# Rework of the pipeline's last three steps: squares, scaling and output stores split differently among VectorE, ScalarE and the sync queue

A Trainium2 kernel in raw Bass, reviewed for correctness before it was run.

## The reference

~~~python
import numpy as np
import jax
import jax.numpy as jnp
def _softmax(x, axis=-1):
    return jax.nn.softmax(x, axis=axis)
def _gelu(x):
    return jax.nn.gelu(x, approximate=True)
def _silu(x):
    return jax.nn.silu(x)
def _sigmoid(x):
    return jax.nn.sigmoid(x)
def _layernorm(x, axis=-1, eps=1e-05):
    m = jnp.mean(x, axis=axis, keepdims=True)
    v = jnp.var(x, axis=axis, keepdims=True)
    return (x - m) / jnp.sqrt(v + eps)
def _scatter_add(tgt, idx, src, axis=0):
    return tgt.at[idx].add(src)
def _segment_sum(src, seg, n):
    return jax.ops.segment_sum(src, seg, n)
kernel_name = 'mk_gnn_preln_d1_gnn_r64_00b106'
def setup_inputs(seed: int=0):
    np.random.seed(seed)
    _w = jnp.asarray
    def _rec_inputs():
        import jax
        import jax.numpy as jnp
        _gk = jax.random.key(seed)
        x = -0.0003713 + 1 * jax.random.normal(jax.random.fold_in(_gk, 1), (100000, 128), jnp.float32)
        src = jax.random.randint(jax.random.fold_in(_gk, 2), (25000,), 0, 100000, jnp.int32)
        dst = jnp.minimum((100000 * jax.random.uniform(jax.random.fold_in(_gk, 3), (25000,)) ** 2.0).astype(jnp.int32), 99999)
        _o = jnp.argsort(dst, stable=True)
        src = src[_o]
        dst = dst[_o]
        return (x, src, dst)
    x, src, dst = _rec_inputs()
    def _L0_gnn_setup():
        import jax, jax.numpy as jnp
        import numpy as np
        N = 100000
        E = 15625
        D_IN = 128
        D_OUT = 128
        key = jax.random.key(seed)
        ks = jax.random.split(key, 6)
        ego_embedding = jax.random.normal(ks[0], (N, D_IN), dtype=jnp.float32)
        norm = jax.random.uniform(ks[1], (N, 1), dtype=jnp.float32)
        src = jax.random.randint(ks[2], (E,), 0, N, dtype=jnp.int32)
        dst = jax.random.randint(ks[3], (E,), 0, N, dtype=jnp.int32)
        s = 1.0 / np.sqrt(D_IN)
        W1 = jax.random.uniform(ks[4], (D_IN, D_OUT), dtype=jnp.float32, minval=-s, maxval=s)
        W2 = jax.random.uniform(ks[5], (D_IN, D_OUT), dtype=jnp.float32, minval=-s, maxval=s)
        return {'ego_embedding': ego_embedding, 'norm': norm, 'src': src, 'dst': dst, 'W1': W1, 'W2': W2}
    _L0_gnn_all = _L0_gnn_setup()
    _L0_gnn_in = {k: v for k, v in _L0_gnn_all.items() if k in ('W1', 'W2')}
    del _L0_gnn_all
    return {'x': x, 'src': src, 'dst': dst, 'L0_gnn_W1': _L0_gnn_in['W1'], 'L0_gnn_W2': _L0_gnn_in['W2']}
def reference(x, src, dst, L0_gnn_W1, L0_gnn_W2):
    import jax
    import jax.numpy as jnp
    def _L0_gnn_ref(ego_embedding, norm, src, dst, W1, W2):
        import jax, jax.numpy as jnp
        import numpy as np
        N = 100000
        E = 15625
        D_IN = 128
        D_OUT = 128
        h_src = ego_embedding[src]
        h_dst = ego_embedding[dst]
        msg = h_src @ W1 + h_src * h_dst @ W2
        msg = msg * (norm[src] * norm[dst])
        h_N = jax.ops.segment_sum(msg, dst, num_segments=N)
        h_N = h_N + ego_embedding @ W1
        h = jnp.where(h_N >= 0, h_N, 0.2 * h_N)
        nrm = jnp.sqrt(jnp.sum(h * h, axis=1, keepdims=True))
        h = h / jnp.maximum(nrm, 1e-12)
        return h
    deg = jnp.maximum(jax.ops.segment_sum(jnp.ones(dst.shape, jnp.float32), dst, num_segments=100000), 1.0)
    deg_isqrt = deg ** (-0.5)
    h = jnp.maximum(_layernorm(x, axis=-1), 0.0)
    x = x + _L0_gnn_ref(h, deg_isqrt[:, None], src, dst, L0_gnn_W1, L0_gnn_W2)
    return x
_drawn_inputs = setup_inputs
def setup_inputs(seed=0):
    import zlib
    import numpy as np
    out = dict(_drawn_inputs(seed))
    spreads = {}
    factors = {'L0_gnn_W2': 3.703}
    for name, (base, spread) in spreads.items():
        noise = np.random.default_rng([zlib.crc32(name.encode()), seed]).standard_normal(out[name].shape)
        drawn = base * np.exp(spread * noise) if base else spread * noise
        out[name] = jnp.asarray(drawn.astype(out[name].dtype))
    for name, factor in factors.items():
        out[name] = (out[name] * factor).astype(out[name].dtype)
    return out
~~~

## The kernel before

This version passed the check below.

Parts that the change does not touch are left out, as marked.

~~~python
from contextlib import ExitStack
import numpy as np
import concourse.bass as bass
from concourse import mybir
ALU = mybir.AluOpType
ACT = mybir.ActivationFunctionType
AX = mybir.AxisListType
F32 = mybir.dt.float32
F16 = mybir.dt.float16
BF16 = mybir.dt.bfloat16
I32 = mybir.dt.int32
P = 128
D = 128
EPS = 1e-5
NORM_MIN = 1e-12
SLOPE = 0.2
TD = 16
TE = 4
TS = TD + 2 * TE
NZ = 4
NQ = TD // 4
BUFS = 4
XBUFS = 12
UN = 12
class Step:
    def __init__(self, blk, r):
        self.blk, self.r = blk, r
    def __call__(self, d=0):
        return self.blk * UN + (self.r + d)
    def buf(self, d=0, n=BUFS):
        return (self.r + d) % n
    def dma(self, d=0, per=1, n=BUFS):
        return (self.blk * (UN // n) + ((self.r + d) // n + 1)) * (16 * per)
def gnn_preln_kernel(nc, x, src, dst, W1, W2, out):
    N = x.shape[0]
    E = src.shape[0]
    CH = P * TD
    STEPS = -(-N // CH)
    G = STEPS * TE
    assert G * P >= E and D == x.shape[1]
    LASTP = (N - (STEPS - 1) * CH) // TD
    assert (STEPS - 1) * CH + LASTP * TD == N
    Q = G // 2
    QW = 2 * P
    QF = E // QW
    QR = E - QF * QW
    assert QF == Q - 1 and 0 < QR < QW
    RW = G
    RL = E - (P - 1) * RW
    assert 0 < RL <= RW and 2 * RW + TE <= 512
    BEYOND = 1 << 17
    assert N < BEYOND
    PAD = float(1 << 20)
    AHEAD = 5
    LOOPS = (STEPS - 1 - AHEAD) // UN
    srcd = nc.dram_tensor("src_rows", [Q, QW], F32).ap()
    nfd = nc.dram_tensor("same_segment", [Q, QW], BF16).ap()
    GP = G * P
    CW = 4 * P
    padded = nc.dram_tensor("padded_edges", [2, GP], I32).ap()
    sdst = nc.dram_tensor("sorted_dst", [GP + 2, 1], I32).ap()
    ssrc = nc.dram_tensor("sorted_src", [GP + 2, 1], I32).ap()
    flagd = nc.dram_tensor("late_flag", [1, 1], I32).ap()
    lated = nc.dram_tensor("edge_rows", [Q * P, 2 * D], F32).ap()
    with ExitStack() as ctx:
        def sb(name, shape, dt=F32):
            return ctx.enter_context(nc.sbuf_tensor(name, shape, dt))
        def sem(name):
            return ctx.enter_context(nc.semaphore(name))
        def sems(name, n=BUFS):
            return [sem(f"{name}{i}") for i in range(n)]
        ident = sb("ident", [P, P])
# ... lines 73 to 98 left out
        prod = sb("prod", [P, 2, TE * P])
        msg = sb("msg", [P, 2, TE * D])
        ye = sb("ye", [P, BUFS, TE * D])
        oe = sb("oe", [P, BUFS, TE, D])
        bst = sb("bst", [P, 2, TS * 3])
        mean = bst[:, :, 1::3]
        m2 = bst[:, :, 2::3]
        guard = sb("guard", [P, BUFS, TD + TE])
        spread = sb("spread", [P, 2, 2 * TE])
        bia = sb("bia", [P, 2, 2 * TE])
        ss = sb("ss", [P, BUFS, TD + TE])
        d2 = sb("d2", [P, TD + 3 * TE])
        dd = sb("dd", [P, TD + 3 * TE])
        rd = sb("rd", [P, 2, TD + 3 * TE])
        junk = sb("junk", [P, TD + TE, D], BF16)
        cjk = sb("cjk", [P, TE, RW], BF16)
        idx = sb("idx", [P, STEPS, 3, 2, 2], I32)
        idl = sb("idl", [P, Q, 2], I32)
        nd = sb("nd", [P, Q, 2])
        stage = sb("stage", [P, XBUFS, 2 * TE], I32)
        sstage = sb("sstage", [P, BUFS, TE], I32)
        lstage = sb("lstage", [P, 2, 2], I32)
        nf16 = sb("nf16", [Q, QW], BF16)
        rowi = sb("rowi", [Q, 2], I32)
        lim = sb("lim", [Q, 1])
        endc = sb("endc", [Q, 7])
# ... lines 125 to 148 left out
        pt = ctx.enter_context(nc.psum_tensor("pt", [P, 2, 512], F32))
        pu = ctx.enter_context(nc.psum_tensor("pu", [P, 2, 512], F32))
        pe_s = ctx.enter_context(nc.psum_tensor("pe_s", [P, 512], F32))
        pe_d = ctx.enter_context(nc.psum_tensor("pe_d", [P, 512], F32))
        acc = ctx.enter_context(nc.psum_tensor("acc", [P, 512], F32))
        pe_x = ctx.enter_context(nc.psum_tensor("pe_x", [P, 512], F32))
# ... lines 155 to 221 left out
        em_done = sem("em_done")
        msg_done = sem("msg_done")
        ye_done = sem("ye_done")
        t_done = sem("t_done")
        t_evac = sem("t_evac")
        m_done = sem("m_done")
        u_evac = sem("u_evac")
        y_done = sem("y_done")
        sq_done = sem("sq_done")
        ss_done = sem("ss_done")
        d2_ready = sem("d2_ready")
        dd_ready = sem("dd_ready")
        rd_ready = sem("rd_ready")
        f_done = sem("f_done")
        z_done = sem("z_done")
        late_got = sems("late_got", 2)
        late_put = sem("late_put")
        lstaged = sem("lstaged")
        def steps(eng, do, last):
            for i in range(UN):
                do(Step(0, i), i)
            with eng.Fori(1, LOOPS) as blk:
                for r in range(UN):
                    do(Step(blk, r), None)
            for i in range(LOOPS * UN, last + 1):
                do(Step(LOOPS, i - LOOPS * UN), i)
        def has(i, d):
            return i is None or 0 <= i + d < STEPS
        def whole(n):
            return [(0, n // 16 * 16), (n // 16 * 16, n)] if n % 16 else [(0, n)]
        def chunk(t, s, i, d):
            if i is not None and i + d == STEPS - 1:
                return t[(STEPS - 1) * CH:N, :].rearrange("(p t) f -> p (t f)", t=TD), whole(LASTP)
            return t[bass.ds(s(d) * CH, CH), :].rearrange("(p t) f -> p (t f)", t=TD), whole(P)
        def more(i, d):
            return 16 * (len(whole(LASTP)) - 1) if i is not None and i + d == STEPS - 1 else 0
        block = ctx.enter_context(nc.Block())
        @block.sync
        def _(sp):
            sp.dma_start(w1[:], W1).then_inc(s_w, 16)
            sp.dma_start(w2[:], W2).then_inc(s_w, 16)
            sp.wait_ge(s_filled, 1)
            flat = lambda t, a, b, q: t[a:b].rearrange("(q w) -> q w", q=q)
            for row, shift in ((0, 0), (2, 1), (3, None)):
                rows_of = flat(src, 0, QF * QW, QF) if shift is None else flat(dst, shift, QF * QW + shift, QF)
                for lo, hi in whole(QF):
                    sp.dma_start(nat[lo:hi, row, :], rows_of[lo:hi]).then_inc(s_nat, 16)
            sp.dma_start(nat[1:QF, 1, :], flat(dst, QW - 1, QF * QW - 1, QF - 1)).then_inc(s_nat, 16)
            sp.dma_start(nat[0:1, 1, 1:QW], flat(dst, 0, QW - 1, 1)).then_inc(s_nat, 16)
# ... lines 271 to 274 left out
            for a, at in ((0, 0), (1, 1)):
                for lo, hi in ((0, 112), (112, P - 1)):
                    sp.dma_start(fdp[at + lo:at + hi, a, :], flat(dst, lo * RW, hi * RW, hi - lo)).then_inc(s_fd, 16)
            sp.dma_start(fdp[P - 1:P, 0, 0:RL], flat(dst, (P - 1) * RW, E, 1)).then_inc(s_fd, 16)
            sp.dma_start(fdp[0:1, 1, 0:RL], flat(dst, (P - 1) * RW, E, 1)).then_inc(s_fd, 16)
# ... lines 280 to 292 left out
            sp.wait_ge(s_late, 1)
            sp.dma_start(flagd, fli[:]).then_inc(s_flag, 16)
            def do(s, i):
                if has(i, 0):
                    if has(i, -4):
                        sp.wait_ge(f_done, s(-3))
                    src_rows, parts = chunk(x, s, i, 0)
                    for half, loaded in enumerate((x_loaded, x_loaded2)):
                        f = slice(half * TD * D // 2, (half + 1) * TD * D // 2)
                        for lo, hi in parts:
                            sp.dma_start(xin[lo:hi, s.buf(), f], src_rows[lo:hi, f]).then_inc(loaded[s.buf()], 16)
                    sp.dma_start(
                        same[:, s.buf(), :],
                        same_flat[bass.ds(s() * (TE * P), TE * P)].rearrange("(o w) -> o w", o=1).to_broadcast([P, TE * P]),
                    ).then_inc(same_loaded[s.buf()], 16)
                if has(i, 3):
                    if has(i, -1):
                        sp.wait_ge(ge_done, s())
                    load_srow(s, 3)
                if has(i, -4):
                    sp.wait_ge(f_done, s(-3))
                    dst_rows, parts = chunk(out, s, i, -4)
                    for lo, hi in parts:
                        sp.dma_start(dst_rows[lo:hi], xo[lo:hi, s.buf(-4, 2), :]).then_inc(out_stored[s.buf(-4)], 16)
                    sp.dma_start(lated[bass.ds(s(-4) * (2 * P), 2 * P), :].rearrange("(h p) w -> p h w", h=2),
                                 oe[:, s.buf(-4), :, :].rearrange("p (h t) f -> p h (t f)", h=2)
                                 ).then_inc(late_stored[s.buf(-4)], 16)
            steps(sp, do, STEPS + 3)
            for b in range(BUFS):
                n = len(range(b, STEPS, BUFS))
                sp.wait_ge(out_stored[b], 16 * n + (more(STEPS - 1, 0) if b == (STEPS - 1) % BUFS else 0))
                sp.wait_ge(late_stored[b], 16 * n)
        @block.gpsimd
        def _(pool):
            pool.memset(ident[:], 0.0).then_inc(s_zero, 1)
            pool.iota(iotai, pattern=[[1, QW]], base=0, channel_multiplier=0)
            pool.iota(rowi[:, 0:1], pattern=[[0, 1]], base=0, channel_multiplier=1).then_inc(s_iota, 1)
            pool.wait_ge(s_zero, 1)
            pool.affine_select(out=ident[:], in_=ident[:], compare_op=ALU.not_equal, fill=1.0, base=0,
                               pattern=[[-1, P]], channel_multiplier=1).then_inc(s_ident, 1)
            pool.wait_ge(s_uflag, 1)
            unsorted = pool.value_load(ufli[:], min_val=0, max_val=1)
            with pool.If(unsorted > 0):
                pool.wait_ge(u_begin, 1)
                for a, row in enumerate((0, 3)):
                    pool.dma_start(padded[a].rearrange("(q w) -> q w", q=Q), nat[:, row, :]).then_inc(u_pad, 16)
                pool.iota(cioi, pattern=[[1, CW]], base=0, channel_multiplier=0)
                pool.iota(place, pattern=[[0, 1]], base=0, channel_multiplier=1)
# ... lines 341 to 360 left out
                def stage_group(g, b):
                    pool.tensor_copy(estage[:, b, :], ecol[:, bass.ds(g, 1), :].rearrange("p o c -> p (o c)")
                                     ).then_inc(u_staged, 1)
                def put_group(g, b, first=False, last=False):
                    if not first:
                        pool.wait_ge(u_put, g * 32)
# ... lines 367 to 392 left out
            row_limit = pool.to_reg(N - 1)
            def gather(to, rows, index, limit, done):
                pool.indirect_dma_start(out=to, out_offset=None, in_=rows,
                                        in_offset=bass.IndirectOffsetOnAxis(ap=index, axis=0),
                                        bounds_check=limit, oob_is_err=False).then_inc(done, 16)
            def scatter(rows, index, done):
                pool.indirect_dma_start(out=out, out_offset=bass.IndirectOffsetOnAxis(ap=index, axis=0),
                                        in_=rows, in_offset=None,
                                        bounds_check=row_limit, oob_is_err=False).then_inc(done, 16)
            def stage_gather(s, d):
                pool.tensor_copy(stage[:, s.buf(d, XBUFS), :],
# ... lines 404 to 409 left out
            def gather_rows(s, i, d):
                b = s.buf(d, XBUFS)
                if has(i, d - XBUFS):
                    pool.wait_ge(relu_done, s(d - XBUFS + 1))
                    pool.wait_ge(f_done, s(d - XBUFS + 1))
                after = d - XBUFS + 1
                if has(i, after):
                    used = s.buf(after, XBUFS)
                    pool.wait_ge(xs_got[used], s.dma(after, TE, XBUFS))
                    pool.wait_ge(xd_got[used], s.dma(after, TE, XBUFS))
                pool.wait_ge(staged, s(d + 1))
                if has(i, d + 1):
# ... lines 422 to 424 left out
                for k in range(TE):
                    gather(xd[:, b, k, :], x, stage[:, b, TE + k:TE + k + 1], row_limit, xd_got[b])
            stage_gather(Step(0, 0), 0)
            stage_scatter(Step(0, 0), 0)
            for i in range(AHEAD):
                gather_rows(Step(0, i), i, 0)
            def do(s, i):
                if has(i, AHEAD):
                    gather_rows(s, i, AHEAD)
                if has(i, -3):
                    b = s.buf(-3)
                    pool.wait_ge(f_done, s(-2))
                    pool.wait_ge(out_stored[b], s.dma(-3) + more(i, -3))
                    if has(i, -4):
                        pool.wait_ge(out_stored[s.buf(-4)], s.dma(-4))
                    if has(i, -6):
                        pool.wait_ge(scattered[s.buf(-6)], s.dma(-6, TE))
                    pool.wait_ge(sstaged, s(-2))
                    if has(i, -2):
                        stage_scatter(s, -2)
                    for k in range(TE):
                        scatter(oe[:, b, k, :], sstage[:, b, k:k + 1], scattered[b])
            steps(pool, do, STEPS + 2)
            for b in range(BUFS):
                n = len(range(b, STEPS, BUFS))
                pool.wait_ge(scattered[b], 16 * TE * n)
                pool.wait_ge(out_stored[b], 16 * n + (more(STEPS - 1, 0) if b == (STEPS - 1) % BUFS else 0))
                pool.wait_ge(late_stored[b], 16 * n)
            pool.wait_ge(s_flag, 16)
            late = pool.value_load(flagd, min_val=0, max_val=1)
            with pool.If(late > 0):
                def bring(q, b):
                    pool.tensor_copy(lstage[:, b, :], idl[:, bass.ds(q, 1), :].rearrange("p o h -> p (o h)")
                                     ).then_inc(lstaged, 1)
                    pool.dma_start(lrow[:, b, :], lated[bass.ds(q * P, P), :]).then_inc(late_got[b], 16)
                def put(q, b, times, first=False, last=False):
                    pool.wait_ge(late_got[b], times * 16 + 16)
                    if not first:
                        pool.wait_ge(late_put, q * 32)
                    pool.wait_ge(lstaged, q + 1)
                    if not last:
                        bring(q + 1, 1 - b)
                    for h in range(2):
# ... lines 468 to 477 left out
        def _(dve):
# ... lines 479 to 500 left out
            dve.tensor_scalar(nident[:], ident[:], -1.0, None, ALU.mult).then_inc(s_const, 1)
            dve.wait_ge(s_nat, 16 * (6 + 3 * len(whole(QF))))
            dve.scalar_tensor_tensor(flf, nat[:, 1, :], 0.0, nat[:, 0, :], ALU.add, ALU.is_gt, accum_out=ucol[:]
                                     ).then_inc(s_unsorted, 1)
# ... lines 505 to 532 left out
            with dve.If(unsorted > 0):
# ... lines 534 to 552 left out
                with dve.Fori(0, GP // CW) as c:
# ... lines 554 to 558 left out
                    with dve.Fori(0, G) as g:
                        dve.wait_ge(u_ch, c * each + g + (before + 1))
                        dve.tensor_scalar(cjunk, crowf, thr[:, bass.ds(g, 1)], None, ALU.is_lt, ALU.add,
                                          accum_out=cacc[:, bass.ds(g, 1)]).then_inc(u_ch, 1)
                    for k in range(4):
                        dve.wait_ge(u_ch, c * each + (before + 1 + G + k))
                        dve.scalar_tensor_tensor(cjunk, crowf, dcf[:, bass.ds(c * 4 + k, 1)], masks[:, k, :],
                                                 ALU.is_equal, ALU.mult, accum_out=tie[:, k:k + 1]).then_inc(u_ch, 1)
                    dve.wait_ge(u_ch, c * each + (before + 1 + G + 4))
                    dve.tensor_tensor(rank, rank, cacc, ALU.add).then_inc(u_ch, 1)
                    dve.wait_ge(u_ch, c * each + (before + 2 + G + 4))
                    dve.tensor_tensor(rank[:, bass.ds(c * 4, 4)], rank[:, bass.ds(c * 4, 4)], tie, ALU.add
                                      ).then_inc(u_ch, 1)
                dve.wait_ge(u_ch, GP // CW * each + before)
                dve.tensor_scalar(ecol[:, :, 0], rank, 1.0, None, ALU.add).then_inc(u_rank, 1)
                dve.wait_ge(u_rank, 1)
                dve.wait_ge(u_back, 112)
# ... lines 576 to 604 left out
            dve.tensor_tensor_scan(rows[0:1, 8, Q - 1::-1], rows[0:1, 7, Q - 1::-1], rows[0:1, 6, Q - 1::-1], 0.0,
                                   ALU.mult, ALU.add).then_inc(s_totalrow, 1)
            dve.wait_ge(s_totals, 1)
            chain(dve.tensor_copy(flr[:], pe_d[0:Q, 0:1]))
# ... lines 609 to 621 left out
            dve.tensor_scalar(edge[:, 0:1], first[:], -1.0, 0.5, ALU.mult, ALU.add)
            dve.tensor_scalar(edge[:, 1:2], first[:], -1.0, -0.5, ALU.mult, ALU.add).then_inc(s_first, 1)
            chain(dve.tensor_scalar(cjk[:, 0, :], fdp[:, 1, :], first[:, 0:1], None, ALU.is_equal, ALU.add, accum_out=fcarf[:]))
            dve.tensor_scalar(fcar[:, 0:1], fcarf[:], 0.5, None, ALU.mult)
# ... lines 626 to 633 left out
            s4f = s4[:].rearrange("p q h -> p (q h)")
            def count_one(s, d, half, k):
                if k == 0:
                    dve.wait_ge(lk_done, s(d) * 2 + (half + 1))
                one = dve.tensor_scalar(cjk[:, half * 2 + k, :], pe_x[:, k * RW:(k + 1) * RW],
                                        s4f[:, bass.ds(s(d) * TE + (half * 2 + k), 1)], None,
                                        ALU.is_equal, ALU.add, accum_out=cnt[:, half * 2 + k:half * 2 + k + 1])
                if k == 1:
                    one.then_inc(cnt_done, 1)
            def degrees(s, d):
                dve.wait_ge(cnt_done, s(d) * 2 + 2)
                dve.scalar_tensor_tensor(deg[:], cnt[:], 1.0, pe_x[:, 2 * RW:2 * RW + TE], ALU.max, ALU.add
                                         ).then_inc(dg_chain, 1)
            def norms_of(s, d):
                dve.wait_ge(dg_chain, s(d + 1))
                dve.tensor_tensor(spread[:, s.buf(d, 2), 0:TE], deg[:], ndf[:, bass.ds(s(d) * TE, TE)], ALU.mult
                                  ).then_inc(dg_done, 1)
            def edge_spread(s, d):
                dve.wait_ge(dg_done, s(d + 1))
                dve.wait_ge(edge_bn_done, s(d + 1))
                dve.scalar_tensor_tensor(d2[:, TD + TE:TD + 3 * TE], m2[:, s.buf(d, 2), TD:TS], EPS * D,
                                         spread[:, s.buf(d, 2), :], ALU.add, ALU.mult).then_inc(d2_ready, 1)
            def edge_bias(s, d):
                dve.scalar_tensor_tensor(bia[:, s.buf(d, 2), :], mean[:, s.buf(d, 2), TD:TS], -1.0,
# ... lines 658 to 669 left out
            def row_pair(s, d, at, rows):
                return dve.bn_stats(bst[:, s.buf(d, 2), at * 3:(at + 2) * 3], rows)
            def stats_dense(s, d, first, last, i=None):
                b = s.buf(d)
                if first == 0:
                    dve.wait_ge(x_loaded[b], s.dma(d) + more(i, d))
                for t in range(first, last, 2):
                    if t == TD // 2:
                        dve.wait_ge(x_loaded2[b], s.dma(d) + more(i, d))
                    pair = row_pair(s, d, t, xin[:, b, t * D:(t + 2) * D].rearrange("p (r f) -> p f r", r=2))
                if last == TD:
                    pair.then_inc(bn_done, 1)
            def stats_edges(s, d, k):
                e = s.buf(d, XBUFS)
                at = k % 2 * 2
                if k == 0:
                    dve.wait_ge(xs_got[e], s.dma(d, TE, XBUFS))
                if k == 2:
                    dve.wait_ge(xd_got[e], s.dma(d, TE, XBUFS))
                rows_in = (xs, xd)[k // 2]
                pair = row_pair(s, d, TD + 2 * k, rows_in[:, e, at:at + 2, :].rearrange("p r f -> p f r"))
                if k == 3:
                    pair.then_inc(edge_bn_done, 1)
            def stats_guard(s, d):
                dve.wait_ge(bn_done, s(d + 1))
                dve.tensor_scalar(guard[:, s.buf(d), 0:TD], m2[:, s.buf(d, 2), 0:TD], NORM_MIN * NORM_MIN / D,
                                  EPS * NORM_MIN * NORM_MIN, ALU.mult, ALU.add)
            def out_edges(s, first, last):
                b, e = s.buf(-2), s.buf(-2, XBUFS)
                for t in range(first, last):
                    dve.scalar_tensor_tensor(oe[:, b, t, :], ye[:, b, t * D:(t + 1) * D], rd[:, s.buf(0, 2), TD + t:TD + t + 1],
                                             xd[:, e, t, :], ALU.mult, ALU.add)
            def out_dense(s, first, last):
                b = s.buf(-2)
                for t in range(first, last):
                    f = slice(t * D, (t + 1) * D)
                    dve.scalar_tensor_tensor(xo[:, s.buf(-2, 2), f], ybuf[:, b, f], rd[:, s.buf(0, 2), t:t + 1],
                                                   xin[:, b, f], ALU.mult, ALU.add)
            def leaky_quarter(s, q):
                yq = ybuf[:, s.buf(-1), q * 512:(q + 1) * 512]
                done = dve.scalar_tensor_tensor(yq, yq, SLOPE, yq, ALU.mult, ALU.max)
                if q == 3:
                    done.then_inc(y_done, 1)
            stats_dense(Step(0, 0), 0, 0, TD, 0)
            for k in range(4):
                stats_edges(Step(0, 0), 0, k)
            edge_spread(Step(0, 0), 0)
            stats_guard(Step(0, 0), 0)
            dve.wait_ge(dd_ready, 1)
            dve.reciprocal(rd[:, 1, :], dd[:]).then_inc(rd_ready, 1)
            dve.wait_ge(rd_ready, 1)
            edge_bias(Step(0, 0), 0)
            def do(s, i):
                if has(i, -1):
                    b, h, hp = s.buf(-1), s.buf(-1, 2), s.buf(-2, 2)
                    dve.wait_ge(et_done, s())
                    dve.wait_ge(same_loaded[b], s.dma(-1))
                    if has(i, -3):
                        dve.wait_ge(em_done, s(-2))
# ... lines 729 to 743 left out
                if has(i, 2):
                    count_one(s, 2, 0, 0)
                if has(i, -1):
                    leaky_quarter(s, 1)
                if has(i, 1):
                    stats_edges(s, 1, 1)
                if has(i, 2):
                    count_one(s, 2, 0, 1)
                if has(i, 1):
                    stats_edges(s, 1, 2)
                if has(i, 1):
                    stats_edges(s, 1, 3)
                if has(i, -1):
                    leaky_quarter(s, 2)
                if has(i, -2):
                    dve.wait_ge(ss_done, s(-1))
                    norms = dve.tensor_tensor(d2[:, 0:TD + TE], ss[:, s.buf(-2), :], guard[:, s.buf(-2), :], ALU.max)
                    if not has(i, 1):
                        norms.then_inc(d2_ready, 1)
                if has(i, 1):
                    edge_spread(s, 1)
                if has(i, -1):
                    leaky_quarter(s, 3)
                if has(i, 1) and has(i, -1):
                    dve.wait_ge(t_done, s() * NQ)
                if has(i, 1):
                    stats_dense(s, 1, 0, 4, i)
                dve.wait_ge(dd_ready, s(2))
                if has(i, -1):
                    dve.wait_ge(relu_done, s())
                dve.reciprocal(rd[:, s.buf(0, 2), :], dd[:]).then_inc(rd_ready, 1)
                if has(i, 1):
                    stats_dense(s, 1, 4, 6, i)
                dve.wait_ge(rd_ready, s(2))
                if has(i, 1):
                    edge_bias(s, 1)
                if has(i, -2):
                    if has(i, -6):
                        dve.wait_ge(scattered[s.buf(-2)], s.dma(-6, TE))
                        dve.wait_ge(late_stored[s.buf(-2)], s.dma(-6))
                    if has(i, -4):
                        dve.wait_ge(out_stored[s.buf(-4)], s.dma(-4))
                if has(i, -2):
                    out_edges(s, 0, 2)
                if has(i, 1):
                    stats_dense(s, 1, 6, 8, i)
                if has(i, -2):
                    out_edges(s, 2, 4)
                if has(i, 1):
                    stats_dense(s, 1, 8, 10, i)
                if has(i, -2):
                    out_dense(s, 0, 2)
                if has(i, 1):
                    stats_dense(s, 1, 10, 12, i)
                if has(i, -2):
                    out_dense(s, 2, 4)
                if has(i, 1):
                    stats_dense(s, 1, 12, 14, i)
                if has(i, -2):
                    out_dense(s, 4, 6)
                if has(i, 1):
                    stats_dense(s, 1, 14, 16, i)
                if has(i, -2):
                    out_dense(s, 6, 8)
                if has(i, 1):
                    stats_guard(s, 1)
                if has(i, -2):
                    out_dense(s, 8, 9)
                if has(i, 2):
                    count_one(s, 2, 1, 0)
                if has(i, -2):
                    out_dense(s, 9, 10)
                if has(i, 2):
                    count_one(s, 2, 1, 1)
                if has(i, -2):
                    out_dense(s, 10, 11)
                if has(i, 2):
                    degrees(s, 2)
                if has(i, -2):
                    out_dense(s, 11, 12)
                if has(i, 2):
                    norms_of(s, 2)
                if has(i, -2):
                    b, f = s.buf(-2), slice((TD - NZ) * D, TD * D)
                    dve.wait_ge(z_done, s(-1))
                    dve.tensor_tensor(xo[:, s.buf(-2, 2), f], ybuf[:, b, f], xin[:, b, f], ALU.add).then_inc(f_done, 1)
                if has(i, -1):
                    mb = msg[:, s.buf(-1, 2), :]
                    dve.wait_ge(msg_done, s())
                    dve.scalar_tensor_tensor(ye[:, s.buf(-1), :], mb, SLOPE, mb, ALU.mult, ALU.max
                                             ).then_inc(ye_done, 1)
            steps(dve, do, STEPS + 1)
        @block.scalar
        def _(act):
            def row_signs(s, d, i=None):
                h = s.buf(d, 2)
                act.wait_ge(srow_loaded[s.buf(d)], s.dma(d))
                if i is None or i + d >= 2:
                    act.wait_ge(lk_done, s(d - 1) * 2)
                for sign in range(2):
# ... lines 844 to 850 left out
            def do(s, i):
# ... lines 852 to 856 left out
                def copy_quarter(q):
                    act.wait_ge(m_done, s() * NQ + (q + 1))
                    act.copy(ybuf[:, s.buf(), q * 512:(q + 1) * 512], pu[:, q % 2, :]).then_inc(u_evac, 1)
                def relu_rows(to, rows, scale, bias):
                    for t in range(TE):
                        last = act.activation(to[:, t, :], rows[:, t, :], ACT.Relu, bias=bias[:, t:t + 1],
                                              scale=scale[:, t:t + 1])
                    return last
                def squares(d, first, last):
                    b = s.buf(d)
                    for t in range(first, last):
                        act.activation(junk[:, t, :], ybuf[:, b, t * D:(t + 1) * D], ACT.Square,
                                       accum_out=sums[:, b, t:t + 1])
                if has(i, -1):
                    act.wait_ge(et_done, s())
                    if has(i, -3):
                        act.wait_ge(em_done, s(-2))
                        act.wait_ge(prod_done, s(-2))
                    act.copy(hdt[:, s.buf(-1, 2), :], pe_d[:]).then_inc(hdt_done, 1)
                if has(i, 0):
                    relu_quarter(0)
                if has(i, -2):
                    squares(-2, 10, 13)
                if has(i, 0):
                    relu_quarter(1)
                if has(i, -2):
                    squares(-2, 13, TD)
                if has(i, 0):
                    if has(i, -4):
                        act.wait_ge(f_done, s(-3))
                    copy_quarter(0)
                if has(i, 3):
                    row_signs(s, 3, i)
                if has(i, -2):
                    b = s.buf(-2)
                    act.wait_ge(ye_done, s(-1))
                    for t in range(TE):
                        last = act.activation(junk[:, TD + t, :], ye[:, b, t * D:(t + 1) * D], ACT.Square,
                                              accum_out=sums[:, b, TD + t:TD + t + 1])
                    last.then_inc(sq_done, 1)
                if has(i, 0):
                    relu_quarter(2)
                if has(i, -2):
                    act.wait_ge(sq_done, s(-1))
                    act.copy(ss[:, b, :], sums[:, b, :]).then_inc(ss_done, 1)
                if has(i, 0):
                    e, h, scs = s.buf(0, XBUFS), s.buf(0, 2), rd[:, s.buf(-1, 2), TD + TE:TD + 3 * TE]
                    act.wait_ge(affine_ready, s(1))
                    if has(i, -2):
                        act.wait_ge(et_done, s(-1))
                    relu_rows(hs[:, h], xs[:, e], scs[:, 0:TE], bia[:, h, 0:TE])
                act.wait_ge(d2_ready, s(2))
                act.wait_ge(rd_ready, s(1))
                act.activation(dd[:], d2[:], ACT.Sqrt).then_inc(dd_ready, 1)
                if has(i, 0):
                    copy_quarter(1)
                    relu_quarter(3)
                    relu_rows(hd[:, h], xd[:, e], scs[:, TE:2 * TE], bia[:, h, TE:2 * TE]).then_inc(relu_done, 1)
                if has(i, -1):
                    act.wait_ge(em_done, s())
                    if has(i, -3):
                        act.wait_ge(ye_done, s(-2))
                    act.copy(msg[:, s.buf(-1, 2), :], pe_m[:]).then_inc(msg_done, 1)
                if has(i, -2):
                    act.wait_ge(rd_ready, s(2))
                    for t in range(TD - NZ, TD):
                        row = ybuf[:, s.buf(-2), t * D:(t + 1) * D]
                        last = act.activation(row, row, ACT.Copy, scale=rd[:, s.buf(0, 2), t:t + 1])
                    last.then_inc(z_done, 1)
                if has(i, -1):
                    act.wait_ge(y_done, s())
                    squares(-1, 0, 3)
                if has(i, 0):
                    copy_quarter(2)
                if has(i, -1):
                    squares(-1, 3, 5)
                if has(i, 0):
                    copy_quarter(3)
                if has(i, -1):
                    squares(-1, 5, 10)
            steps(act, do, STEPS + 1)
        @block.tensor
        def _(pe):
            pe.wait_ge(s_const, 1)
            pe.wait_ge(s_unsorted, 1)
            pe.matmul(pe_x[0:1, 0:Q], ucol[:, 0:1], ident[0:Q, 0:Q], start=True, stop=True).then_inc(s_urow, 1)
            pe.wait_ge(s_endc, 1)
            for a, row in enumerate((0, 1, 3, 4)):
                for h in range(2):
                    last = pe.transpose(turned[a][:, h * P:h * P + Q], natf[:, row, h * P:(h + 1) * P], ident[0:Q, 0:Q])
            last.then_inc(s_turn, 1)
            for k, c in enumerate((0, 1, 2, 4)):
                last = pe.matmul(pe_s[0:1, k * P:k * P + Q], endc[:, c:c + 1], ident[0:Q, 0:Q], start=True, stop=True)
            last.then_inc(s_ends, 1)
# ... lines 951 to 964 left out
            pe.wait_ge(s_w, 32)
            def lookup(s, d, half, i=None):
                h = s.buf(d, 2)
                if half == 0:
# ... lines 969 to 971 left out
                if half or i is None or i + d > 0:
                    pe.wait_ge(cnt_done, s(d) * 2 + half)
                for k in range(2):
                    edges = slice((half * 2 + k) * P, (half * 2 + k + 1) * P)
# ... lines 976 to 987 left out
            def do(s, i):
# ... lines 989 to 1030 left out
                if has(i, 0):
# ... lines 1032 to 1035 left out
                    if has(i, -1):
                        pe.wait_ge(msg_done, s())
                        pe.wait_ge(hdt_done, s())
                    for t in range(TE):
# ... lines 1040 to 1044 left out
def kernel(**inputs):
# ... lines 1046 to 1049 left out
    for name in ("x", "src", "dst", "L0_gnn_W1", "L0_gnn_W2"):
        a = np.ascontiguousarray(inputs[name])
        arrays[f"in_{name}"] = a
        args.append(nc.dram_tensor(f"in_{name}", a.shape, mybir.dt.from_np(a.dtype), kind="ExternalInput").ap())
    out = nc.dram_tensor("out", arrays["in_x"].shape, F32, kind="ExternalOutput").ap()
# ... lines 1055 to 1058 left out
~~~

## The change

The change shortens the tail of the software pipeline, where no new tile's statistics are left to fill VectorE. In the last steps VectorE takes six of the sixteen row square-sums and, for two tiles, all of the dense output rows, while ScalarE gives up its row scaling there. For the final tile ScalarE scales half of the rows and VectorE the other half, and the store goes out in two halves as each becomes ready. The late-flag load is also moved ahead of the final drain waits.

~~~diff
--- before.py
+++ after.py
@@ -19,8 +19,9 @@
 TS = TD + 2 * TE
 NZ = 4
 NQ = TD // 4
 BUFS = 4
+HS = 6
 XBUFS = 12
 UN = 12
 class Step:
     def __init__(self, blk, r):
@@ -111,8 +112,9 @@
         dd = sb("dd", [P, TD + 3 * TE])
         rd = sb("rd", [P, 2, TD + 3 * TE])
         junk = sb("junk", [P, TD + TE, D], BF16)
         cjk = sb("cjk", [P, TE, RW], BF16)
+        junk2 = cjk[:].rearrange("p t w -> p (t w)")[:, 0:HS * D].rearrange("p (r f) -> p r f", r=HS)
         idx = sb("idx", [P, STEPS, 3, 2, 2], I32)
         idl = sb("idl", [P, Q, 2], I32)
         nd = sb("nd", [P, Q, 2])
         stage = sb("stage", [P, XBUFS, 2 * TE], I32)
@@ -233,8 +235,11 @@
         dd_ready = sem("dd_ready")
         rd_ready = sem("rd_ready")
         f_done = sem("f_done")
         z_done = sem("z_done")
+        half_done = sem("half_done")
+        last_done = sem("last_done")
+        dsq_done = sem("dsq_done")
         late_got = sems("late_got", 2)
         late_put = sem("late_put")
         lstaged = sem("lstaged")
         def steps(eng, do, last):
@@ -254,8 +259,10 @@
                 return t[(STEPS - 1) * CH:N, :].rearrange("(p t) f -> p (t f)", t=TD), whole(LASTP)
             return t[bass.ds(s(d) * CH, CH), :].rearrange("(p t) f -> p (t f)", t=TD), whole(P)
         def more(i, d):
             return 16 * (len(whole(LASTP)) - 1) if i is not None and i + d == STEPS - 1 else 0
+        def more_out(i, d):
+            return 16 * (2 * len(whole(LASTP)) - 1) if i is not None and i + d == STEPS - 1 else 0
         block = ctx.enter_context(nc.Block())
         @block.sync
         def _(sp):
             sp.dma_start(w1[:], W1).then_inc(s_w, 16)
@@ -308,20 +315,30 @@
                 if has(i, 3):
                     if has(i, -1):
                         sp.wait_ge(ge_done, s())
                     load_srow(s, 3)
-                if has(i, -4):
+                if i == STEPS + 3:
+                    dst_rows, parts = chunk(out, s, i, -4)
+                    for half, done in enumerate((half_done, last_done)):
+                        f = slice(half * TD * D // 2, (half + 1) * TD * D // 2)
+                        sp.wait_ge(done, 1)
+                        for lo, hi in parts:
+                            sp.dma_start(dst_rows[lo:hi, f], xo[lo:hi, s.buf(-4, 2), f]
+                                         ).then_inc(out_stored[s.buf(-4)], 16)
+                    sp.wait_ge(f_done, s(-3))
+                elif has(i, -4):
                     sp.wait_ge(f_done, s(-3))
                     dst_rows, parts = chunk(out, s, i, -4)
                     for lo, hi in parts:
                         sp.dma_start(dst_rows[lo:hi], xo[lo:hi, s.buf(-4, 2), :]).then_inc(out_stored[s.buf(-4)], 16)
+                if has(i, -4):
                     sp.dma_start(lated[bass.ds(s(-4) * (2 * P), 2 * P), :].rearrange("(h p) w -> p h w", h=2),
                                  oe[:, s.buf(-4), :, :].rearrange("p (h t) f -> p h (t f)", h=2)
                                  ).then_inc(late_stored[s.buf(-4)], 16)
             steps(sp, do, STEPS + 3)
             for b in range(BUFS):
                 n = len(range(b, STEPS, BUFS))
-                sp.wait_ge(out_stored[b], 16 * n + (more(STEPS - 1, 0) if b == (STEPS - 1) % BUFS else 0))
+                sp.wait_ge(out_stored[b], 16 * n + (more_out(STEPS - 1, 0) if b == (STEPS - 1) % BUFS else 0))
                 sp.wait_ge(late_stored[b], 16 * n)
         @block.gpsimd
         def _(pool):
             pool.memset(ident[:], 0.0).then_inc(s_zero, 1)
@@ -433,9 +450,9 @@
                     gather_rows(s, i, AHEAD)
                 if has(i, -3):
                     b = s.buf(-3)
                     pool.wait_ge(f_done, s(-2))
-                    pool.wait_ge(out_stored[b], s.dma(-3) + more(i, -3))
+                    pool.wait_ge(out_stored[b], s.dma(-3) + more_out(i, -3))
                     if has(i, -4):
                         pool.wait_ge(out_stored[s.buf(-4)], s.dma(-4))
                     if has(i, -6):
                         pool.wait_ge(scattered[s.buf(-6)], s.dma(-6, TE))
@@ -444,15 +461,15 @@
                         stage_scatter(s, -2)
                     for k in range(TE):
                         scatter(oe[:, b, k, :], sstage[:, b, k:k + 1], scattered[b])
             steps(pool, do, STEPS + 2)
+            pool.wait_ge(s_flag, 16)
+            late = pool.value_load(flagd, min_val=0, max_val=1)
             for b in range(BUFS):
                 n = len(range(b, STEPS, BUFS))
                 pool.wait_ge(scattered[b], 16 * TE * n)
-                pool.wait_ge(out_stored[b], 16 * n + (more(STEPS - 1, 0) if b == (STEPS - 1) % BUFS else 0))
+                pool.wait_ge(out_stored[b], 16 * n + (more_out(STEPS - 1, 0) if b == (STEPS - 1) % BUFS else 0))
                 pool.wait_ge(late_stored[b], 16 * n)
-            pool.wait_ge(s_flag, 16)
-            late = pool.value_load(flagd, min_val=0, max_val=1)
             with pool.If(late > 0):
                 def bring(q, b):
                     pool.tensor_copy(lstage[:, b, :], idl[:, bass.ds(q, 1), :].rearrange("p o h -> p (o h)")
                                      ).then_inc(lstaged, 1)
@@ -693,24 +710,36 @@
             def stats_guard(s, d):
                 dve.wait_ge(bn_done, s(d + 1))
                 dve.tensor_scalar(guard[:, s.buf(d), 0:TD], m2[:, s.buf(d, 2), 0:TD], NORM_MIN * NORM_MIN / D,
                                   EPS * NORM_MIN * NORM_MIN, ALU.mult, ALU.add)
-            def out_edges(s, first, last):
+            def out_edges(s, first, last, done=None):
                 b, e = s.buf(-2), s.buf(-2, XBUFS)
                 for t in range(first, last):
-                    dve.scalar_tensor_tensor(oe[:, b, t, :], ye[:, b, t * D:(t + 1) * D], rd[:, s.buf(0, 2), TD + t:TD + t + 1],
-                                             xd[:, e, t, :], ALU.mult, ALU.add)
-            def out_dense(s, first, last):
+                    row = dve.scalar_tensor_tensor(oe[:, b, t, :], ye[:, b, t * D:(t + 1) * D],
+                                                   rd[:, s.buf(0, 2), TD + t:TD + t + 1],
+                                                   xd[:, e, t, :], ALU.mult, ALU.add)
+                if done is not None:
+                    row.then_inc(done, 1)
+            def out_dense(s, first, last, done=None):
                 b = s.buf(-2)
                 for t in range(first, last):
                     f = slice(t * D, (t + 1) * D)
-                    dve.scalar_tensor_tensor(xo[:, s.buf(-2, 2), f], ybuf[:, b, f], rd[:, s.buf(0, 2), t:t + 1],
+                    row = dve.scalar_tensor_tensor(xo[:, s.buf(-2, 2), f], ybuf[:, b, f], rd[:, s.buf(0, 2), t:t + 1],
                                                    xin[:, b, f], ALU.mult, ALU.add)
+                if done is not None:
+                    row.then_inc(done, 1)
             def leaky_quarter(s, q):
                 yq = ybuf[:, s.buf(-1), q * 512:(q + 1) * 512]
                 done = dve.scalar_tensor_tensor(yq, yq, SLOPE, yq, ALU.mult, ALU.max)
                 if q == 3:
                     done.then_inc(y_done, 1)
+            def last_squares(s, first, last):
+                b = s.buf(-1)
+                for t in range(first, last):
+                    row = ybuf[:, b, t * D:(t + 1) * D]
+                    one = dve.scalar_tensor_tensor(junk2[:, t, :], row, 1.0, row, ALU.mult, ALU.mult,
+                                                   accum_out=ss[:, b, t:t + 1])
+                return one
             stats_dense(Step(0, 0), 0, 0, TD, 0)
             for k in range(4):
                 stats_edges(Step(0, 0), 0, k)
             edge_spread(Step(0, 0), 0)
@@ -756,15 +785,22 @@
                 if has(i, -1):
                     leaky_quarter(s, 2)
                 if has(i, -2):
                     dve.wait_ge(ss_done, s(-1))
+                    if i is not None and i >= STEPS:
+                        dve.wait_ge(dsq_done, i - STEPS + 1)
                     norms = dve.tensor_tensor(d2[:, 0:TD + TE], ss[:, s.buf(-2), :], guard[:, s.buf(-2), :], ALU.max)
                     if not has(i, 1):
                         norms.then_inc(d2_ready, 1)
                 if has(i, 1):
                     edge_spread(s, 1)
                 if has(i, -1):
                     leaky_quarter(s, 3)
+                if i is not None and i >= STEPS - 1 and has(i, -1):
+                    dve.wait_ge(y_done, s())
+                    if i >= STEPS:
+                        dve.wait_ge(dsq_done, i - STEPS + 1)
+                    last_squares(s, 0, HS).then_inc(dsq_done, 1)
                 if has(i, 1) and has(i, -1):
                     dve.wait_ge(t_done, s() * NQ)
                 if has(i, 1):
                     stats_dense(s, 1, 0, 4, i)
@@ -782,53 +818,73 @@
                         dve.wait_ge(scattered[s.buf(-2)], s.dma(-6, TE))
                         dve.wait_ge(late_stored[s.buf(-2)], s.dma(-6))
                     if has(i, -4):
                         dve.wait_ge(out_stored[s.buf(-4)], s.dma(-4))
-                if has(i, -2):
-                    out_edges(s, 0, 2)
-                if has(i, 1):
-                    stats_dense(s, 1, 6, 8, i)
-                if has(i, -2):
-                    out_edges(s, 2, 4)
-                if has(i, 1):
-                    stats_dense(s, 1, 8, 10, i)
-                if has(i, -2):
-                    out_dense(s, 0, 2)
-                if has(i, 1):
-                    stats_dense(s, 1, 10, 12, i)
-                if has(i, -2):
-                    out_dense(s, 2, 4)
-                if has(i, 1):
-                    stats_dense(s, 1, 12, 14, i)
-                if has(i, -2):
-                    out_dense(s, 4, 6)
-                if has(i, 1):
-                    stats_dense(s, 1, 14, 16, i)
-                if has(i, -2):
-                    out_dense(s, 6, 8)
-                if has(i, 1):
-                    stats_guard(s, 1)
-                if has(i, -2):
-                    out_dense(s, 8, 9)
-                if has(i, 2):
-                    count_one(s, 2, 1, 0)
-                if has(i, -2):
-                    out_dense(s, 9, 10)
-                if has(i, 2):
-                    count_one(s, 2, 1, 1)
-                if has(i, -2):
-                    out_dense(s, 10, 11)
-                if has(i, 2):
-                    degrees(s, 2)
-                if has(i, -2):
-                    out_dense(s, 11, 12)
-                if has(i, 2):
-                    norms_of(s, 2)
-                if has(i, -2):
-                    b, f = s.buf(-2), slice((TD - NZ) * D, TD * D)
+                if i == STEPS + 1:
+                    b, half = s.buf(-2), TD // 2
+                    out_dense(s, 0, half, half_done)
                     dve.wait_ge(z_done, s(-1))
-                    dve.tensor_tensor(xo[:, s.buf(-2, 2), f], ybuf[:, b, f], xin[:, b, f], ALU.add).then_inc(f_done, 1)
-                if has(i, -1):
+                    for q in range(2):
+                        f = slice((half + q * 4) * D, (half + (q + 1) * 4) * D)
+                        last = dve.tensor_tensor(xo[:, s.buf(-2, 2), f], ybuf[:, b, f], xin[:, b, f], ALU.add)
+                    last.then_inc(last_done, 1)
+                    out_edges(s, 0, TE, f_done)
+                elif i == STEPS:
+                    out_dense(s, 0, 4)
+                    dve.wait_ge(msg_done, s())
+                    dve.scalar_tensor_tensor(ye[:, s.buf(-1), :], msg[:, s.buf(-1, 2), :], SLOPE, msg[:, s.buf(-1, 2), :],
+                                             ALU.mult, ALU.max).then_inc(ye_done, 1)
+                    out_edges(s, 0, TE)
+                    out_dense(s, 4, TD, f_done)
+                elif i == STEPS - 1:
+                    out_edges(s, 0, TE)
+                    out_dense(s, 0, TD, f_done)
+                else:
+                    if has(i, -2):
+                        out_edges(s, 0, 2)
+                    if has(i, 1):
+                        stats_dense(s, 1, 6, 8, i)
+                    if has(i, -2):
+                        out_edges(s, 2, 4)
+                    if has(i, 1):
+                        stats_dense(s, 1, 8, 10, i)
+                    if has(i, -2):
+                        out_dense(s, 0, 2)
+                    if has(i, 1):
+                        stats_dense(s, 1, 10, 12, i)
+                    if has(i, -2):
+                        out_dense(s, 2, 4)
+                    if has(i, 1):
+                        stats_dense(s, 1, 12, 14, i)
+                    if has(i, -2):
+                        out_dense(s, 4, 6)
+                    if has(i, 1):
+                        stats_dense(s, 1, 14, 16, i)
+                    if has(i, -2):
+                        out_dense(s, 6, 8)
+                    if has(i, 1):
+                        stats_guard(s, 1)
+                    if has(i, -2):
+                        out_dense(s, 8, 9)
+                    if has(i, 2):
+                        count_one(s, 2, 1, 0)
+                    if has(i, -2):
+                        out_dense(s, 9, 10)
+                    if has(i, 2):
+                        count_one(s, 2, 1, 1)
+                    if has(i, -2):
+                        out_dense(s, 10, 11)
+                    if has(i, 2):
+                        degrees(s, 2)
+                    if has(i, -2):
+                        out_dense(s, 11, 12)
+                    if has(i, 2):
+                        norms_of(s, 2)
+                    if has(i, -2):
+                        b, f = s.buf(-2), slice((TD - NZ) * D, TD * D)
+                        dve.wait_ge(z_done, s(-1))
+                        dve.tensor_tensor(xo[:, s.buf(-2, 2), f], ybuf[:, b, f], xin[:, b, f], ALU.add).then_inc(f_done, 1)
+                if has(i, -1) and i != STEPS:
                     mb = msg[:, s.buf(-1, 2), :]
                     dve.wait_ge(msg_done, s())
                     dve.scalar_tensor_tensor(ye[:, s.buf(-1), :], mb, SLOPE, mb, ALU.mult, ALU.max
                                              ).then_inc(ye_done, 1)
@@ -874,13 +930,13 @@
                         act.wait_ge(prod_done, s(-2))
                     act.copy(hdt[:, s.buf(-1, 2), :], pe_d[:]).then_inc(hdt_done, 1)
                 if has(i, 0):
                     relu_quarter(0)
-                if has(i, -2):
+                if has(i, -2) and i != STEPS + 1:
                     squares(-2, 10, 13)
                 if has(i, 0):
                     relu_quarter(1)
-                if has(i, -2):
+                if has(i, -2) and i != STEPS + 1:
                     squares(-2, 13, TD)
                 if has(i, 0):
                     if has(i, -4):
                         act.wait_ge(f_done, s(-3))
@@ -897,9 +953,10 @@
                 if has(i, 0):
                     relu_quarter(2)
                 if has(i, -2):
                     act.wait_ge(sq_done, s(-1))
-                    act.copy(ss[:, b, :], sums[:, b, :]).then_inc(ss_done, 1)
+                    of = HS if i is not None and i >= STEPS else 0
+                    act.copy(ss[:, b, of:TD + TE], sums[:, b, of:TD + TE]).then_inc(ss_done, 1)
                 if has(i, 0):
                     e, h, scs = s.buf(0, XBUFS), s.buf(0, 2), rd[:, s.buf(-1, 2), TD + TE:TD + 3 * TE]
                     act.wait_ge(affine_ready, s(1))
                     if has(i, -2):
@@ -916,25 +973,29 @@
                     act.wait_ge(em_done, s())
                     if has(i, -3):
                         act.wait_ge(ye_done, s(-2))
                     act.copy(msg[:, s.buf(-1, 2), :], pe_m[:]).then_inc(msg_done, 1)
-                if has(i, -2):
+                if i is not None and i in (STEPS - 1, STEPS):
+                    pass
+                elif has(i, -2):
                     act.wait_ge(rd_ready, s(2))
-                    for t in range(TD - NZ, TD):
+                    for t in range(TD // 2 if i == STEPS + 1 else TD - NZ, TD):
                         row = ybuf[:, s.buf(-2), t * D:(t + 1) * D]
                         last = act.activation(row, row, ACT.Copy, scale=rd[:, s.buf(0, 2), t:t + 1])
                     last.then_inc(z_done, 1)
+                late = i is not None and i >= STEPS - 1
                 if has(i, -1):
                     act.wait_ge(y_done, s())
-                    squares(-1, 0, 3)
+                    if not late:
+                        squares(-1, 0, 3)
                 if has(i, 0):
                     copy_quarter(2)
-                if has(i, -1):
+                if has(i, -1) and not late:
                     squares(-1, 3, 5)
                 if has(i, 0):
                     copy_quarter(3)
                 if has(i, -1):
-                    squares(-1, 5, 10)
+                    squares(-1, HS if late else 5, TD if i == STEPS else 10)
             steps(act, do, STEPS + 1)
         @block.tensor
         def _(pe):
             pe.wait_ge(s_const, 1)
~~~

## The check

The check is the build for the chip, then a run in the instruction-level simulator with its race detector on. The run must end, and the outputs must be finite and agree with the reference within bounds. The ways it can end:

A. it passes
B. a data race: two accesses to the same memory (SBUF, PSUM or DRAM) that nothing orders, a PSUM bank conflict among them
C. a semaphore race: a wait that different increments can meet, or an increment or clear that is not ordered with a wait and can change what the wait sees
D. deadlock or hang: instructions wait on each other for ever, whether the build finds the cycle, the simulator stops, or the run times out
E. NaN or inf turns up in an output or on the way
F. wrong values: finite, but they differ from the reference by more than the check allows
G. a read of memory that was never written or still holds another tile's data, or an access out of bounds
H. the build refuses the kernel: no space, an operand or instruction that the hardware rules do not allow, or a check of the builder such as low-precision accumulation
I. the chip stops the program with an error

## The review, before the run

Sizes: `CH` = 2048, `STEPS` = 49, `LASTP` = 106, `LOOPS` = 3. The Fori covers steps 12 to 35. Steps 36 onward are unrolled as `Step(3, i - 36)`, so `s(d)` equals i + d. The changed steps are 48, 49 and 50 on VectorE and ScalarE, 51 on GpSimd (its `out_stored` wait), and 52 on the sync queue.

**z_done, the riskiest place.**
- Before the change, ScalarE incremented it once in every step with `has(i, -2)`, that is i = 2 to 50, or 49 times. VectorE's `dve.wait_ge(z_done, s(-1))` at step i asked for i - 1, which matched.
- Now `if i is not None and i in (STEPS - 1, STEPS): pass` removes the increments of steps 48 and 49. Steps 2 to 47 give 46, and step 50 gives one more, so the final value is 47.
- VectorE skips the wait at 48 and 49, where `out_dense(s, 0, TD, f_done)` and `out_dense(s, 4, TD, f_done)` do all rows. The `i == STEPS + 1` branch keeps `dve.wait_ge(z_done, s(-1))`, which at i = 50 asks for 49.
- The only increment shown is `last.then_inc(z_done, 1)`. A hidden extra one would have made the old per-step wait pass early.
- VectorE therefore stops after `half_done`. It never issues the two adds, `last_done`, or the last `f_done`. The sync queue waits on `last_done` at step 52, and GpSimd waits at step 51 for `f_done` ≥ 49 when it holds 48. Nothing releases them.

**Other semaphore counts.**
- `f_done`: one increment per step from 2 to 50, including the new branches. Step 49 brings it to 48, which is what the sync queue asks for at step 51. This is sound apart from the stall.
- `dsq_done`: incremented at 48 and 49. The waits are for 1 (twice at step 49) and 2 (step 50), which match.
- `y_done`: it is i after step i. The new VectorE wait for `s()` orders the read of the in-place leaky result.
- `out_stored[0]`: 12 earlier tiles give 192 and the four final DMAs give 64, so 256. `s.dma(-3) + more_out` = 208 + 48 = 256, and the drain wait agrees.
- `ye_done` and `msg_done`: step 49 performs the leaky edge operation inside its branch, and `i != STEPS` avoids a second one. ScalarE's message copy at 49 needs nothing later from VectorE.

**Buffers.**
- `junk2` uses 768 of the 784 columns of `cjk`. The last `count_one` is at step 46, and `degrees` waits for its `cnt_done`. The two uses of `junk2` are ordered by `dsq_done`.
- `ss`: VectorE writes columns 0 to 5 of tiles 47 and 48. ScalarE copies only `of:TD + TE` with `of = HS` from step 49, so the writes are disjoint. The maximum waits for both `ss_done` and `dsq_done`.
- `sums`: tile 47 gets columns 6–9 at step 48 and 10–15 at step 49. Tile 48 gets 6–15 at step 49. Every column copied was written.
- `ye` read by `out_edges`: ordered through ScalarE's `ye_done` wait and VectorE's `ss_done` wait.
- `rd`: with scaling skipped at 48 and 49, the earlier ScalarE reads were already covered by `z_done` at 46 and 47.
- `xo`: the `out_stored` wait for tile i - 4 remains ahead of every branch.
- Early store of the first half: `half_done` is on the last of eight in-order VectorE instructions.

**Numerics and build.** The square-sums use an fp32 `accum_out` with a bf16 junk output, a form `cjk` already has. For the last tile rows 0–7 are scaled by VectorE and rows 8–15 by ScalarE, with no row scaled twice. The only PSUM accesses that change are ScalarE's own on `sums`. Moving the flag load is harmless, since `s_flag` comes from an early DMA.

The place that deserves the least trust is the `z_done` wait in the `STEPS + 1` branch: it needs 49 and can only see 47. No race or build fault shows up ahead of it.

A 2%, B 2%, C 1%, D 92%, E 0.5%, F 1%, G 0.5%, H 0.5%, I 0.5%.

Forecast: D.

## The result

The version deadlocked.

~~~text
DeadlockException: Deadlock detected!
simulate(): machine quiescent with 11 timeline(s) still parked — deadlock:
  core 0 I-12752: parked on DeviceAcquire { device: Engine { engine: DVE, component: WAIT_STAGE }, role: OTHER, parts: DeviceParts { mask: 65535, mode: 0 } }
  core 0 I-12756: parked on SemWait { wait: SyncWait { sync_type: semaphore, id: 97, ant_name: Some("barrier_Pool_Activation_PE_DVE_SP_release"), wait_mode: sem_ge_imm, wait_value: Some(1), wait_reg: None }, receive_overhead_ns: 4 }
  core 0 I-12758: parked on SemWait { wait: SyncWait { sync_type: semaphore, id: 97, ant_name: Some("barrier_Pool_Activation_PE_DVE_SP_release"), wait_mode: sem_ge_imm, wait_value: Some(1), wait_reg: None }, receive_overhead_ns: 12 }
  core 0 I-1958: parked on SemWait { wait: SyncWait { sync_type: semaphore, id: 220, ant_name: Some("f_done"), wait_mode: sem_ge_imm, wait_value: Some(49), wait_reg: None }, receive_overhead_ns: 8 }
  core 0 I-5628: parked on SemWait { wait: SyncWait { sync_type: semaphore, id: 221, ant_name: Some("z_done"), wait_mode: sem_ge_imm, wait_value: Some(49), wait_reg: None }, receive_overhead_ns: 7 }
  core 0 I-5629: parked on DeviceAcquire { device: Engine { engine: DVE, component: WAIT_STAGE }, role: OTHER, parts: DeviceParts { mask: 65535, mode: 0 } }
  core 0 I-5630: parked on DeviceAcquire { device: Engine { engine: DVE, component: WAIT_STAGE }, role: OTHER, parts: DeviceParts { mask: 65535, mode: 0 } }
  core 0 I-5631: parked on DeviceAcquire { device: Engine { engine: DVE, component: WAIT_STAGE }, role: OTHER, parts: DeviceParts { mask: 65535, mode: 0 } }
  core 0 I-5632: parked on DeviceAcquire { device: Engine { engine: DVE, component: WAIT_STAGE }, role: OTHER, parts: DeviceParts { mask: 65535, mode: 0 } }
  core 0 I-5633: parked on DeviceAcquire { device: Engine { engine: DVE, component: WAIT_STAGE }, role: OTHER, parts: DeviceParts { mask: 65535, mode: 0 } }
  core 0 I-746: parked on SemWait { wait: SyncWait { sync_type: semaphore, id: 223, ant_name: Some("last_done"), wait_mode: sem_ge_imm, wait_value: Some(1), wait_reg: None }, receive_overhead_ns: 0 }
  The program has branches, so an instruction said to be still to come may never run.
  Core 0: DVE is stuck at I-5628 (TensorTensor, kernel.py:828): z_done (Sem221) is 47 and must be >= 49. Everything found on this core that adds to it has run; ACT I-8575 (Activation, kernel.py:983) is the last in program order.
[cut]
~~~

## The repair

A later version passed the same check. Against the failing version:

~~~diff
--- before.py
+++ after.py
@@ -816,19 +816,19 @@
                 if has(i, -2):
                     if has(i, -6):
                         dve.wait_ge(scattered[s.buf(-2)], s.dma(-6, TE))
                         dve.wait_ge(late_stored[s.buf(-2)], s.dma(-6))
                     if has(i, -4):
                         dve.wait_ge(out_stored[s.buf(-4)], s.dma(-4))
                 if i == STEPS + 1:
                     b, half = s.buf(-2), TD // 2
                     out_dense(s, 0, half, half_done)
-                    dve.wait_ge(z_done, s(-1))
+                    dve.wait_ge(z_done, STEPS - 2)
                     for q in range(2):
                         f = slice((half + q * 4) * D, (half + (q + 1) * 4) * D)
                         last = dve.tensor_tensor(xo[:, s.buf(-2, 2), f], ybuf[:, b, f], xin[:, b, f], ALU.add)
                     last.then_inc(last_done, 1)
                     out_edges(s, 0, TE, f_done)
                 elif i == STEPS:
                     out_dense(s, 0, 4)
                     dve.wait_ge(msg_done, s())
                     dve.scalar_tensor_tensor(ye[:, s.buf(-1), :], msg[:, s.buf(-1, 2), :], SLOPE, msg[:, s.buf(-1, 2), :],
~~~

## Why

**The fault.** ScalarE now gives fewer `z_done` increments than VectorE's last wait still counts on. `STEPS` is 49, and `s(-1)` at step i evaluates to i - 1.

Before the change, ScalarE ended its scaling with `last.then_inc(z_done, 1)` in every step where `has(i, -2)` held, that is steps 2 to 50. The total was 49. VectorE's `dve.wait_ge(z_done, s(-1))` matched it step by step.

The change puts `if i is not None and i in (STEPS - 1, STEPS): pass` in front of that block, so steps 48 and 49 give nothing. Steps 2 to 47 give 46 and step 50 gives one, for a total of 47. The `i == STEPS + 1` branch on VectorE kept `dve.wait_ge(z_done, s(-1))`, which asks for 49 at step 50.

**Each stream in code order.**
- ScalarE: the increment of step 47 is number 46. Steps 48 and 49 give none. Step 50 gives number 47, and no step follows.
- VectorE, step 50: `out_dense(s, 0, half, half_done)`, then the `z_done` wait, two adds with `last_done` on the second, then `out_edges(s, 0, TE, f_done)`.
- GpSimd, step 51: `pool.wait_ge(f_done, s(-2))`, which asks for 49.
- Sync, step 52: waits on `half_done`, then on `last_done`, and later on `f_done`.

ScalarE is not waiting for VectorE here. It has finished its increments, so this is a wait that nothing can meet rather than a ring of waits. The message says so: `z_done (Sem221) is 47 and must be >= 49. Everything found on this core that adds to it has run`.

The other parked entries follow from this.
- I-5628 is a TensorTensor on VectorE, the first of the two adds.
- I-5629 to I-5633 are five entries queued for VectorE's wait stage. Their number fits the second add and the four rows of `out_edges`.
- I-746 waits for `last_done`, whose increment sits behind the stuck wait.
- I-1958 waits for `f_done` at 49. Steps 2 to 49 give 48, and number 49 comes from `out_edges` in step 50. The sync queue is already held at `last_done`, so this fits GpSimd's step 51.
- The two barrier entries, I-12756 and I-12758, fit engines that reached the end and wait for the rest. I-12752 also queues for VectorE's wait stage.

**The repair.** One line changes: `dve.wait_ge(z_done, STEPS - 2)` asks for 47. That can be reached, and it is also the right value. Number 47 is the increment on ScalarE's last scaling activation in step 50, so the adds still start only after rows 8 to 15 of `ybuf` are scaled. A value of 46 or less would already be met after step 47 and would leave that scaling and the adds unordered (not run). The repair therefore cures the fault and does not merely silence the check.

Waits of earlier steps need no change: at step 47 VectorE asks for 46, and 46 have been given. Steps 48 and 49 have no `z_done` wait on VectorE.

**Not involved.** The repair leaves the rest of the change as it was and passes. That includes `dsq_done`, `junk2`, the split copy into `ss`, the `out_stored` counts through `more_out`, the two half stores and the moved flag load.

The log does not name the engine of I-1958 or I-746. Their assignment rests on code order.

## On a chip

The fault would also hang a chip: ScalarE's code gives only 47 increments over all its steps, so VectorE's wait for 49 could never be met whatever the timing. This rests on the count in the code and on the Trainium skill, "Debugging Trainium Hangs", which lists unsatisfiable semaphore waits as a cause of kernel hangs. No chip run is shown.

## The review in hindsight

The review forecast D and named the wait and both numbers, as the tool later reported them. It also named the `last_done` and `f_done` waits left behind, which the tool lists without naming their engines. The deciding step was to count `z_done` over every trip on both sides: "Steps 2 to 47 give 46, and step 50 gives one more, so the final value is 47", set against "which at i = 50 asks for 49".

It also handled the left-out lines soundly. It argued that a hidden extra increment would have let the old per-step wait pass early, and the tool's statement that every increment found had run agrees with that.

Its safe findings on `dsq_done`, `f_done`, `out_stored`, `ss` and `junk2` are consistent with the passing repair, which touches none of those lines. No real flaw in the review shows up in the evidence.

## What to carry to other kernels

When a change skips a producer's block in some trips of a loop, recount its semaphore from the start: a later wait whose value comes from the trip number may now ask for too much, even in trips where the producer still runs. Compare the total given with the largest value asked for, on each engine. When correcting the wait, choose the value that only the needed increment can reach, since a smaller one can end the hang but lose the ordering.
